# Moving batch 5's routing weights to the GpSimd path and re-timing the last router tiles around the start of the expert loop

A Trainium2 kernel in raw Bass, reviewed for correctness before it was run.

## The reference

~~~python
import numpy as np
import jax
import jax.numpy as jnp
def _softmax(x, axis=-1):
    return jax.nn.softmax(x, axis=axis)
def _gelu(x):
    return jax.nn.gelu(x, approximate=True)
def _silu(x):
    return jax.nn.silu(x)
def _sigmoid(x):
    return jax.nn.sigmoid(x)
def _layernorm(x, axis=-1, eps=1e-05):
    m = jnp.mean(x, axis=axis, keepdims=True)
    v = jnp.var(x, axis=axis, keepdims=True)
    return (x - m) / jnp.sqrt(v + eps)
def _scatter_add(tgt, idx, src, axis=0):
    return tgt.at[idx].add(src)
def _segment_sum(src, seg, n):
    return jax.ops.segment_sum(src, seg, n)
kernel_name = 'mk_flamingo_gated_d1_seqx_r4_4e5f4d'
def setup_inputs(seed: int=0):
    np.random.seed(seed)
    _w = jnp.asarray
    def _rec_inputs():
        import jax
        import jax.numpy as jnp
        _rk = jax.random.key(seed)
        x = -0.000125 + 0.9999 * jax.random.normal(jax.random.fold_in(_rk, 1), (8, 256, 512), jnp.float32)
        _lenS = 256 - jax.random.randint(jax.random.fold_in(_rk, 7), (8,), 0, max(1, 256 // 4) + 1, jnp.int32)
        _lenS2 = 256 - jax.random.randint(jax.random.fold_in(_rk, 8), (8,), 0, max(1, 256 // 4) + 1, jnp.int32)
        _ctx_2048P = jax.random.normal(jax.random.fold_in(_rk, 11), (8, 16, 512), jnp.float32)
        _ctx_2048c = jax.random.dirichlet(jax.random.fold_in(_rk, 511), 0.3 * jnp.ones((16,), jnp.float32), (8, 256))
        _ctx_2048t = jnp.einsum('bsk,bkd->bsd', _ctx_2048c, _ctx_2048P)
        _ctx_2048t = _ctx_2048t * jax.lax.rsqrt(jnp.mean(jnp.square(_ctx_2048t)) + 1e-12) * 0.953939
        ctx_2048 = -0.000514642 + 1.00011 * (_ctx_2048t + 0.3 * jax.random.normal(jax.random.fold_in(_rk, 611), (8, 256, 512), jnp.float32))
        _validS = jnp.arange(256)[None, :] < _lenS[:, None]
        _validS2 = jnp.arange(256)[None, :] < _lenS2[:, None]
        _causal = jnp.tril(jnp.ones((256, 256), dtype=bool))
        mask_BxS2_bk0 = jnp.logical_not(jnp.broadcast_to(_validS2[:, :], (8, 256)))
        _g = jax.random.normal(jax.random.fold_in(_rk, 9001), (2, 1), jnp.float32)
        _g = jnp.sign(_g) * jnp.maximum(jnp.abs(_g), 1.0) + (_g == 0) * 1.0
        g_xattn = _g[0]
        g_ffn = _g[1]
        return (x, ctx_2048, mask_BxS2_bk0, g_xattn, g_ffn)
    x, ctx_2048, mask_BxS2_bk0, g_xattn, g_ffn = _rec_inputs()
    def _L0_xattn_setup():
        import jax, jax.numpy as jnp
        import numpy as np
        key = jax.random.key(seed)
        k1, k2, k3 = jax.random.split(key, 3)
        B, S, D, M = (8, 512, 512, 128)
        hidden_states = jax.random.normal(k1, (B, S, D), dtype=jnp.float32)
        memory_tokens = jax.random.normal(k2, (B, M, D), dtype=jnp.float32)
        memory_mask = jax.random.randint(k3, (B, M), 0, 2).astype(jnp.bool_)
        return {'hidden_states': hidden_states, 'memory_tokens': memory_tokens, 'memory_mask': memory_mask}
    _L0_xattn_all = _L0_xattn_setup()
    _L0_xattn_in = {k: v for k, v in _L0_xattn_all.items() if k in ()}
    del _L0_xattn_all
    def _L0_ffn_setup():
        import jax, jax.numpy as jnp
        import numpy as np
        HIDDEN = 512
        INTER = 192
        NUM_EXPERTS = 8
        TOP_K = 2
        BATCH, SEQ = (1, 512)
        key = jax.random.key(seed)
        k_x, k_r, k_g, k_u, k_d = jax.random.split(key, 5)
        sH = 1.0 / np.sqrt(HIDDEN)
        sI = 1.0 / np.sqrt(INTER)
        return {'x': jax.random.normal(k_x, (BATCH, SEQ, HIDDEN), dtype=jnp.float32), 'w_router': jax.random.normal(k_r, (NUM_EXPERTS, HIDDEN), dtype=jnp.float32) * sH, 'w_gate': jax.random.normal(k_g, (NUM_EXPERTS, INTER, HIDDEN), dtype=jnp.float32) * sH, 'w_up': jax.random.normal(k_u, (NUM_EXPERTS, INTER, HIDDEN), dtype=jnp.float32) * sH, 'w_down': jax.random.normal(k_d, (NUM_EXPERTS, HIDDEN, INTER), dtype=jnp.float32) * sI}
    _L0_ffn_all = _L0_ffn_setup()
    _L0_ffn_in = {k: v for k, v in _L0_ffn_all.items() if k in ('w_router', 'w_gate', 'w_up', 'w_down')}
    del _L0_ffn_all
    return {'x': x, 'ctx_2048': ctx_2048, 'mask_BxS2_bk0': mask_BxS2_bk0, 'g_xattn': g_xattn, 'g_ffn': g_ffn, 'L0_ffn_w_router': _L0_ffn_in['w_router'], 'L0_ffn_w_gate': _L0_ffn_in['w_gate'], 'L0_ffn_w_up': _L0_ffn_in['w_up'], 'L0_ffn_w_down': _L0_ffn_in['w_down']}
def reference(x, ctx_2048, mask_BxS2_bk0, g_xattn, g_ffn, L0_ffn_w_router, L0_ffn_w_gate, L0_ffn_w_up, L0_ffn_w_down):
    import jax
    import jax.numpy as jnp
    def _L0_xattn_ref(hidden_states, memory_tokens, memory_mask):
        import jax, jax.numpy as jnp
        import numpy as np
        B, S, D = hidden_states.shape
        scale = 1.0 / jnp.sqrt(jnp.asarray(D, hidden_states.dtype))
        scores = jnp.einsum('bsd,bmd->bsm', hidden_states, memory_tokens) * scale
        neg_inf = jnp.asarray(-1e+30, scores.dtype)
        scores = jnp.where(memory_mask[:, None, :], scores, neg_inf)
        attn = jax.nn.softmax(scores, axis=-1)
        readout = jnp.einsum('bsm,bmd->bsd', attn, memory_tokens)
        valid_b = jnp.any(memory_mask, axis=-1)
        out = jnp.where(valid_b[:, None, None], readout, jnp.zeros_like(readout))
        return out
    def _L0_ffn_ref(x, w_router, w_gate, w_up, w_down):
        import jax, jax.numpy as jnp
        import numpy as np
        HIDDEN = 512
        INTER = 192
        NUM_EXPERTS = 8
        TOP_K = 2
        BATCH, SEQ = (1, 512)
        B, S, H = x.shape
        T = B * S
        xt = x.reshape(T, H)
        probs = jax.nn.softmax(xt @ w_router.T, axis=-1)
        top_v, top_i = jax.lax.top_k(probs, TOP_K)
        top_v = top_v / jnp.sum(top_v, axis=-1, keepdims=True)
        comb = jnp.zeros((T, NUM_EXPERTS), dtype=xt.dtype)
        comb = comb.at[jnp.arange(T)[:, None], top_i].add(top_v)
        g = jnp.einsum('th,eih->tei', xt, w_gate)
        u = jnp.einsum('th,eih->tei', xt, w_up)
        act = jax.nn.silu(g) * u
        out = jnp.einsum('tei,ehi,te->th', act, w_down, comb)
        return out.reshape(B, S, H)
    x = x + jnp.tanh(g_xattn[0]) * _L0_xattn_ref(_layernorm(x, axis=-1), ctx_2048, mask_BxS2_bk0)
    x = x + jnp.tanh(g_ffn[0]) * _L0_ffn_ref(_layernorm(x, axis=-1), L0_ffn_w_router, L0_ffn_w_gate, L0_ffn_w_up, L0_ffn_w_down)
    return x
_drawn_inputs = setup_inputs
def setup_inputs(seed=0):
    import zlib
    import numpy as np
    out = dict(_drawn_inputs(seed))
    spreads = {}
    factors = {}
    for name, (base, spread) in spreads.items():
        noise = np.random.default_rng([zlib.crc32(name.encode()), seed]).standard_normal(out[name].shape)
        drawn = base * np.exp(spread * noise) if base else spread * noise
        out[name] = jnp.asarray(drawn.astype(out[name].dtype))
    for name, factor in factors.items():
        out[name] = (out[name] * factor).astype(out[name].dtype)
    return out
~~~

## The kernel before

This version passed the check below.

Parts that the change does not touch are left out, as marked.

~~~python
import concourse.bass as bass
from concourse import mybir
from concourse.alu_op_type import AluOpType as ALU
from contextlib import ExitStack, nullcontext
B, S, D = 8, 256, 512
T = B * S
E, I = 8, 192
NTK = 16
NT = 39
NTP = 40
NF = 2 * T // 128
KC = 4
DW = 520
NB = 7
ROWS = T + 128 * NB
NU = 5 * E
NST = 8
SPLIT = [0, 1, 2] + [2] * 5 + [3, 2, 3, 2, 3, 2, 2]
EV = 2
VS = [(7, 4), (6, 4), (7, 0), (7, 1), (7, 2), (7, 3), (6, 0), (6, 1), (6, 2), (6, 3)]
NV = 5
VA = 3
NA = NU - 2 * NV
EB = 4
NE = 4 * EB - 7
NEP = (NE + 3) // 4 * 4
NL = 32
NXT = 7
EPS = 1e-5
DB = 6
GATHERS = [[6, 7, 8], [], [], [9], [10, 11], [12, 13]] + [[j + 8] for j in range(6, NT - 8)] + [[]] * 8
SIDES = [(2, 2, 5), (2, 2, 3), (1, 1, 2), (1, 1, 2), (2, 2, 2), (2, 2, 3), (1, 3, 4), (2, 1, 4)] + [(0, 0, 0)] * 31
AHEAD = 12
SCALE = float(D) ** -0.5
def flamingo(nc, x, ctxn, ctxt, mask, gates, wr, wgu, wd1, wd2, cst, cstb, out):
    fp32 = mybir.dt.float32
    f32r = mybir.dt.float32r
    bf16 = mybir.dt.bfloat16
    fp16 = mybir.dt.float16
    i32 = mybir.dt.int32
    u32 = mybir.dt.uint32
    ACT = mybir.ActivationFunctionType
    AX = mybir.AxisListType
    x2s = nc.dram_tensor("x2s", [T, DW], fp32, kind="Internal").ap()
    ctx = ExitStack()
    with ctx:
        def sb(name, shape, dt=fp32, where=None):
            return (where or ctx).enter_context(nc.sbuf_tensor(name, shape, dt))
        def pb(name):
            return ctx.enter_context(nc.psum_tensor(name, [128, 512], fp32))
        def sem(name):
            return ctx.enter_context(nc.semaphore(name))
        WGh = sb("WGh", [128, E, KC, 2 * I], f32r)
        WGl = sb("WGl", [128, E, KC, 2 * I], f32r)
        WD1h = sb("WD1h", [128, E, D], f32r)
        WD1l = sb("WD1l", [128, E, D], f32r)
        WD2 = sb("WD2", [128, E, D], f32r)
        WGhf = WGh[:].rearrange("p e k c -> p (e k c)")
        WGlf = WGl[:].rearrange("p e k c -> p (e k c)")
        CS = sb("CS", [128, 525])
        ident = CS[:, 0:128]
        io128 = CS[:, 128:256]
        tv = CS[:, 256:272]
        io8 = CS[:, 272:304].rearrange("p (i k e) -> p i k e", i=2, k=2)
        lte = CS[:, 320:336].rearrange("p (a e) -> p a e", a=2)
        lq = CS[:, 336:337]
        eq = CS[:, 337:338]
        rcol = CS[:, 338:339]
        eps2 = CS[:, 340:341]
        mhalf = CS[:, 341:342]
        io40 = CS[:, 342:382]
        padr = CS[:, 446:486]
        bit = CS[:, 486:516]
        euler = CS[:, 516:517]
        ones64 = CS[:, 382:446]
        CB = sb("CB", [128, 272], bf16)
        tri = CB[:, 0:128]
        onesb = CB[:, 128:256]
        idb = CB[:, 256:264]
        ebr = CB[:, 264:272]
        WR = sb("WR", [128, KC, E])
# ... lines 82 to 88 left out
        nmx = sb("nmx", [128, 16])
        rsum = sb("rsum", [128, 16])
        rinv = sb("rinv", [128, 16])
        GB = sb("GB", [128, 10])
        comb = sb("comb", [128, 16, E])
        OHR = sb("OHR", [128, B + 1, 5, E], bf16)
        OH = OHR[:, :, 0:4, :].rearrange("p b (i k) e -> p b i k e", i=2)
        Rn = OHR[:, :, 4, :]
        ERE = sb("ERE", [1, NEP], i32)
        ERL = sb("ERL", [1, NL], i32)
        IXE = sb("IXE", [128, NEP], i32)
        IXI = sb("IXI", [128, NL], i32)
        IXG = sb("IXG", [128, NL], i32)
        TE = sb("TE", [1, NE - 1])
        ME = sb("ME", [1, NE - 1])
        TV = sb("TV", [1, NE - 1])
        TNE = sb("TNE", [1, 1], i32)
        TN = sb("TN", [1, 2], i32)
        LN = sb("LN", [1, 1], i32)
# ... lines 108 to 110 left out
        WS = sb("WS", [128, 2, 512])
        TA = sb("TA", [128, 4, 128], fp16)
        TB = sb("TB", [128, 4, 128], fp16)
# ... lines 114 to 141 left out
        TF = Y2T[0:1, 1, 0:30]
        TW = Y2T[0:1, 1, 32:62]
        ML = Y2T[0:1, 1, 64:94]
        EJ = sb("EJ", [128, NTP, E])
# ... lines 146 to 148 left out
        X = sb("X", [128, NXT, D], where=a)
        CT = sb("CT", [128, 2, KC, S], where=a)
        CX = sb("CX", [128, 2, 2, D], where=a)
        XL = sb("XL", [128, D], where=a)
        XLT = sb("XLT", [128, 2, KC, 128], where=a)
        P = sb("P", [128, 2, S], where=a)
        PT = sb("PT", [128, 2, 2, 128], where=a)
# ... lines 156 to 158 left out
        NX = 6
        XG = sb("XG", [128, NX, DW], where=b_)
# ... lines 161 to 163 left out
        SG = sb("SG", [128, 2, I], where=b_)
        H = sb("H", [128, 2, 256], where=b_)
# ... lines 166 to 168 left out
        YT = sb("YT", [128, 5, D], where=b_)
        b_.close()
        A0, A1, S0, S1, PO, PL, PC, PTB = [pb(n) for n in ("A0", "A1", "S0", "S1", "PO", "PL", "PC", "PTB")]
        SC = [S0, S1]
# ... lines 173 to 286 left out
        STEPS = NTK + 9
# ... lines 288 to 362 left out
        def _(pool):
# ... lines 364 to 383 left out
            def lov(u):
# ... lines 385 to 388 left out
                last[0] = (s_wx, n)
            def odds(b):
                pool.wait_ge(s_dd, b - DB + 1)
                pool.wait_ge(s_cb, b - 1)
                pool.tensor_tensor(out=e2[:, b % 2, :, 0], in0=euler.to_broadcast([128, 2]), in1=dd[:, :, 0], op=ALU.pow)\
                    .then_inc(s_e2, 1)
                last[0] = (s_e2, b + 1)
            def gather(j):
                if j >= NX:
                    pool.wait_ge(s_tx, j - NX + 1)
                    pool.wait_ge(s_cj, j - NX + 1)
                rows, at = (x2s[0:EB * S, :], IXE[:, j:j + 1]) if j < NE else (x2s, IXG[:, j - NE:j - NE + 1])
                pool.indirect_dma_start(out=XG[:, xg(j), :], out_offset=None, in_=rows,
                                        in_offset=bass.IndirectOffsetOnAxis(ap=at, axis=0))\
                    .then_inc(s_g[j % NX], 16)
            def landed(j):
                pool.wait_ge(s_add[j % NB], 16 * (j // NB + 1))
            def stored(*tiles):
                pool.wait_ge(s_y2, max(tiles) + 1)
                for k in tiles:
                    pool.wait_ge(s_so[k % NXT], 16 * (k // NXT + 1))
            def fence(j):
                bits, i = (early, j - 1) if j < NE else (turns[(j - NE - 1) // 15], (j - NE - 1) % 15)
                with pool.If((bits & (1 << i)) != 0):
                    landed(j - 1)
            rstd(mv1, 0, rs1, s_st1, s_rs1)
            rstd(mv1, 1, rs1, s_st1, s_rs1)
            for s in range(NTK + 1):
                for u in units(s - 1)[0:1]:
                    lo(u)
                if 0 <= s - 3:
                    rstd(mv2, s - 3, rs2, s_st2, s_rs2)
                for u in units(s - 1)[1:]:
                    lo(u)
                if s + 2 < NTK:
                    rstd(mv1, s + 2, rs1, s_st1, s_rs1)
                if VA <= s < VA + NV:
                    lov(NA + NV + s - VA)
            pool.wait_ge(s_ixe, 1)
            pool.wait_ge(s_sy[0], 16 * EB)
            pool.wait_ge(s_sy[1], 16 * EB)
            pool.wait_ge(s_scb[0], 16 * EB)
            stored(9, 10)
            gather(0)
            stored(11)
            gather(1)
            stored(12)
            gather(2)
            rstd(mv2, 14, rs2, s_st2, s_rs2)
            stored(13)
            gather(3)
            rstd(mv2, 15, rs2, s_st2, s_rs2)
            odds(6)
            stored(14, 15)
            for j in range(4, NX):
                gather(j)
            pool.wait_ge(s_tne, 1)
            early = pool.value_load(TNE[0:1, 0:1], min_val=0, max_val=(1 << 13) - 1)
            live = None
            for j in range(NT):
                with lives(pool, live, j):
                    if j == 1:
                        odds(7)
                    pool.wait_ge(s_y, j + 1)
                    if j >= 2:
                        landed(j - 2)
                    if j == NE:
                        landed(j - 1)
                    elif j:
                        fence(j)
                    to = IXE[:, j:j + 1] if j < NE else IXI[:, j - NE:j - NE + 1]
                    pool.indirect_dma_start(out=out, out_offset=bass.IndirectOffsetOnAxis(ap=to, axis=0),
                                            in_=yt(j), in_offset=None, compute_op=ALU.add)\
                        .then_inc(s_add[j % NB], 16)
                    if j + NX == NE:
                        pool.wait_ge(s_ixg, 1)
                        pool.wait_ge(s_sy[0], 16 * 8)
                        pool.wait_ge(s_sy[1], 16 * 8)
                        pool.wait_ge(s_scb[1], 16 * (B - EB))
                    for g in GATHERS[j]:
                        gather(g)
                    if j == NE - 1:
                        pool.wait_ge(s_tn, 1)
                        pool.wait_ge(s_ixi, 1)
                        turns = [pool.value_load(TN[0:1, g:g + 1], min_val=0, max_val=(1 << 15) - 1)
                                 for g in range(2)]
                        live = tiles_of(pool)
        @block.scalar
        def _(act):
            def store_y2(k):
                act.wait_ge(s_y2, k + 1)
                act.dma_start(rows(x2s, k)[:, 0:D], Y2[:, k % 2, :]).then_inc(s_sy[k % 2], 16)
            def store_x2(k):
                act.wait_ge(s_x2, k + 1)
                act.dma_start(rows(out, k), X[:, k % NXT, :]).then_inc(s_so[k % NXT], 16)
            act.wait_ge(s_m, 32)
            act.activation(gt[:, :], gr[:, :], ACT.Tanh).then_inc(s_gt, 1)
            def ev1(k):
                act.wait_ge(s_t1, k + 1)
                if k >= 2:
                    act.wait_ge(s_sc, k - 1)
                act.activation(XLT[:, k % 2, :, :], A0[:, :].rearrange("p (k c) -> p k c", k=KC), ACT.Copy, scale=SCALE)\
                    .then_inc(s_xt, 1)
            def exp(k):
                act.wait_ge(s_mx, k + 1)
                if k >= 2:
                    act.wait_ge(s_tp, k - 1)
                act.activation(P[:, k % 2, :], SC[k % 2][:, 0:S], ACT.Exp, bias=nmx[:, k:k + 1],
                               accum_out=rsum[:, k:k + 1]).then_inc(s_ex, 1)
            def evp(k):
                act.wait_ge(s_tp, k + 1)
                if k >= 2:
# ... lines 501 to 503 left out
                act.activation(PT[:, k % 2, :, :], SC[k % 2][:, 256:512].rearrange("p (k c) -> p k c", k=2),
                               ACT.Copy, scale=GB[:, k // 2:k // 2 + 1]).then_inc(s_pt, 1)
            def ev2(k):
                act.wait_ge(s_t2, k + 1)
                if k >= 1:
# ... lines 509 to 524 left out
            def hi(u):
                act.wait_ge(s_ws[u % NST], 16 * (u // NST + 1))
                act.activation(wunit(u)[2], wunit(u)[1], ACT.Copy).then_inc(s_wh, 1)
            def weigh(b):
                act.wait_ge(s_lc, b + 1)
                if b >= 2:
# ... lines 531 to 535 left out
                act.activation(den[:, b % 2, :, :], e2[:, b % 2, :, :], ACT.Identity, bias=ones64[:, 0:1])\
                    .then_inc(s_den, 1)
            def xhi(j):
                act.wait_ge(s_tx, j + 1)
                if j >= 2:
                    act.wait_ge(s_gu, j - 1)
                act.activation(XTh[:, j % 2, :, :], A0[:, :].rearrange("p (k c) -> p k c", k=KC),
                               ACT.Copy).then_inc(s_xh, 1)
            def silu(j):
                act.wait_ge(s_gu, j + 1)
                if j >= 2:
                    act.wait_ge(s_h, j - 1)
                act.activation(SG[:, j % 2, :], SC[j % 2][:, 0:I], ACT.Silu).then_inc(s_sg, 1)
            def hhi(j):
                act.wait_ge(s_th, j + 1)
                if j >= 2:
                    act.wait_ge(s_dn, j - 1)
                act.activation(HTh[:, j % 2, :, :], SC[j % 2][:, 0:256].rearrange("p (k c) -> p k c", k=2),
                               ACT.Copy).then_inc(s_hh, 1)
            def yev(j):
                act.wait_ge(s_dn, j + 1)
                act.wait_ge(s_cj, j + 1)
                if j >= NB:
                    act.wait_ge(s_add[j % NB], 16 * (j // NB))
                act.activation(yt(j), PO[:, :], ACT.Copy, scale=cj[:, j % 4:j % 4 + 1])\
                    .then_inc(s_y, 1)
            xln(0)
            for s in range(NTK + 1):
                if 0 <= s - 4 < NTK:
                    ev2(s - 4)
                if s < NTK:
                    ev1(s)
                if s + 1 < NTK:
                    xln(s + 1)
                if s == NTK:
                    evp(s - 2)
                if 0 <= s - 4:
                    store_y2(s - 4)
                if 0 <= s - 3:
                    store_x2(s - 3)
                if 0 <= s - 2 < NTK - 2:
                    evp(s - 2)
                if s >= 7 and s % 2 == 1 and (s - 7) // 2 < B:
                    weigh((s - 7) // 2)
                if 0 <= s - 3 < NTK:
                    x2ln(s - 3)
                if 0 <= s - 1 < NTK:
                    exp(s - 1)
                for u in units(s):
                    hi(u)
            evp(15)
            ev2(13)
            store_y2(13)
            weigh(5)
            act.activation(rsum[:, 0:1], rinv[:, 0:1], ACT.Silu)
            store_x2(14)
            x2ln(14)
            store_y2(14)
            xhi(0)
            ev2(14)
            store_x2(15)
            x2ln(15)
            store_y2(15)
            live = None
            for j in range(NT):
                with lives(act, live, j):
                    silu(j)
                    if j == AHEAD:
                        live = tiles_of(act)
                    if j + 1 < NT:
                        xhi(j + 1)
                    if j == 0:
                        ev2(15)
                    if j >= 1:
                        yev(j - 1)
                    hhi(j)
                    if j == 7:
                        act.wait_ge(s_ejp, 1)
                        act.wait_ge(s_er, 1)
                        act.activation(EJ[:, NE:NT, :],
                                       PL[:, 64:64 + (NT - NE) * E].rearrange("p (j e) -> p j e", e=E), ACT.Copy,
                                       scale=GB[:, 8:9]).then_inc(s_ej, 1)
            for j in range(NF, NT + 1):
                with act.If(live == j):
                    yev(j - 1)
        @block.vector
        def _(dve):
            chain = [0]
            def link(ins):
                chain[0] += 1
                ins.then_inc(s_d, 1)
                dve.wait_ge(s_d, chain[0])
            dve.memset(OHR[:, :, :, :], 0.0).then_inc(s_oh0, 1)
            dve.memset(mb[:, :], 0.0)
            dve.memset(sel[:, :], 0.0)
            link(dve.memset(gv[:, :], 0.0))
            def mark(ins):
                chain[0] += 1
                ins.then_inc(s_d, 1)
                return chain[0]
            def need(n):
                dve.wait_ge(s_d, n)
            def stats(src, mv, k, s_out):
                n = mark(dve.bn_stats(st[:, k % 2, :], src))
                yield
                need(n)
                n = mark(dve.bn_aggr(mv[:, k, :], st[:, k % 2, :]))
                yield
                need(n)
                dve.tensor_scalar(mv[:, k, 1:2], mv[:, k, 1:2], EPS, None, ALU.add).then_inc(s_out, 1)
                yield
            def st1(k):
                dve.wait_ge(s_x[k % NXT], 16 * (k // NXT + 1))
                yield from stats(X[:, k % NXT, :], mv1, k, s_st1)
            def nbias(mv, rs, nb, k, s_in, s_out):
                dve.wait_ge(s_in, k + 1)
                dve.tensor_scalar(nb[:, k:k + 1], mv[:, k, 0:1], rs[:, k:k + 1], -1.0, ALU.mult, ALU.mult)\
                    .then_inc(s_out, 1)
                yield
            def rowmax(k):
                dve.wait_ge(s_sc, k + 1)
                dve.reduce_max(nmx[:, k:k + 1], SC[k % 2][:, 0:S], AX.X, negate=True).then_inc(s_mx, 1)
                yield
                yield
            done = {}
            def norm(k):
                if k == 0:
# ... lines 663 to 665 left out
                dve.wait_ge(s_ex, k + 1)
                done[k] = mark(dve.reciprocal(rinv[:, k:k + 1], rsum[:, k:k + 1]))
                yield
                yield
            def x2(k):
                need(done[k])
                dve.wait_ge(s_pv, k + 1)
                xt = X[:, k % NXT, :]
                dve.scalar_tensor_tensor(out=xt, in0=PO[:, :], scalar=rinv[:, k:k + 1], in1=xt,
                                         op0=ALU.mult, op1=ALU.add).then_inc(s_x2, 1)
                yield
# ... lines 677 to 687 left out
            def low_v(u):
# ... lines 689 to 692 left out
                yield
            def top2(b):
                dve.wait_ge(s_rt, 2 * b + 2)
                if b:
                    dve.wait_ge(s_e2, min(b, DB))
                for i in range(2):
                    n = mark(dve.max(out=mx[:, i, :], in_=PL[:, 8 * i:8 * i + 8]))
# ... lines 700 to 706 left out
                yield
                if b >= DB:
                    if b > DB:
                        dve.wait_ge(s_e2, b)
                    dve.tensor_tensor(dd[:, :, :], mx[:, :, 1:2], mx[:, :, 0:1], ALU.subtract).then_inc(s_dd, 1)
                    yield
                if b == 0:
                    dve.wait_ge(s_io, 1)
                if 2 <= b < DB:
                    dve.wait_ge(s_tab, b - 1)
                dve.wait_ge(s_lc, b + 1)
                dve.tensor_tensor(OH[:, b, :, :, :], iop if b < DB else io8, ix[:, :, 0:2].unsqueeze(3).to_broadcast([128, 2, 2, E]),
                                  ALU.is_equal).then_inc(s_hot, 1)
                yield
# ... lines 721 to 726 left out
                yield
            def slots(b):
                dve.wait_ge(s_cum, b + 1)
                n = mark(dve.tensor_tensor(pr, OH[:, b, :, :, :],
# ... lines 731 to 750 left out
                for i in range(2):
                    for k in range(2):
                        dve.tensor_scalar(TB[:, 2 * i + k, :], ioh, rr[:, i, k:k + 1],
                                          tv[:, 2 * b + i:2 * b + i + 1], ALU.is_equal, ALU.mult).then_inc(s_oh, 1)
                        yield
            def coefs(b):
                e, c, p = (e2[:, b % 2, :, :], ccp, pcp) if b < EB else (e2[:, b % 2, :, :], cc[:, :, :], pc[:, :, :, :])
                if b < EB:
                    dve.wait_ge(s_cum, b + 1)
                if b < DB:
                    dve.wait_ge(s_den, b + 1)
                else:
# ... lines 763 to 814 left out
            def queue(*parts):
                for p in parts:
                    yield from p
            side = []
            def weave(main, every):
                def step():
                    while side:
                        if next(side[0], side) is not side:
                            return
                        side.pop(0)
                wait = 0
                for _ in main:
                    for _ in range(wait):
                        step()
                    wait = 2 if every else 1
                while every > 1 and side:
                    step()
            for _ in st1(0):
# ... lines 833 to 854 left out
            def first_experts():
# ... lines 856 to 866 left out
                yield
            def taken():
                dve.wait_ge(s_ere, 1)
                n = mark(dve.tensor_tensor(TE[:, :], ERE[:, 1:NE], ERE[:, 0:NE - 1], ALU.not_equal))
# ... lines 871 to 967 left out
                                  HTh[:, j % 2, :, :].bitcast(fp32), ALU.subtract).then_inc(s_hl, 1)
            def coef(j):
                if j >= 4:
                    dve.wait_ge(s_y, j - 3)
                link(dve.tensor_tensor(cj8[:, j % 2, :], XG[:, xg(j), D:DW], EJ[:, j, :], ALU.mult))
                dve.reduce_sum(cj[:, j % 4:j % 4 + 1], cj8[:, j % 2, :], AX.X).then_inc(s_cj, 1)
            for s in range(NTK + 1):
                main = []
                if 0 <= s - 3 < NTK:
                    main.append(x2(s - 3))
                if s == NTK:
                    main.append(table())
                if s + 2 < NTK:
                    main.append(st1(s + 2))
                if 0 <= s - 3 < NTK:
                    main.append(nbias(mv2, rs2, nb2, s - 3, s_rs2, s_nb2))
                if 0 <= s - 1 < NTK:
                    main.append(rowmax(s - 1))
                if s == NTK:
                    main.append(first_rows())
                if VA <= s < VA + NV:
                    main.append(round_v(NA + NV + s - VA))
                    main.append(round_v(NA + s - VA))
                if s + 2 < NTK:
                    main.append(nbias(mv1, rs1, nb1, s + 2, s_rs1, s_nb1))
                if 0 <= s - 1 < NTK:
                    main.append(norm(s - 1))
                if VA <= s < VA + NV:
                    main.append(low_v(NA + s - VA))
                if s == NTK:
                    main.append(first_experts())
                if s == NTK:
                    side.append(coefs(EB))
                if s >= 6 and s % 2 == 0:
                    side.append(top2((s - 6) // 2))
                if s >= 8 and s % 2 == 0 and s < NTK:
                    side.append(slots((s - 8) // 2))
                    side.append(coefs((s - 8) // 2))
                if s == 2 * EB + 7:
                    side.append(whole())
                weave(queue(*main), s >= 2 * EB + 6)
            def steps(n):
                for _ in range(n):
                    while side and next(side[0], side) is side:
                        side.pop(0)
            def first_xlo():
                xlo(0)
                yield
            side += [slots(4)]
            weave(queue(x2(14), nbias(mv2, rs2, nb2, 14, s_rs2, s_nb2)), False)
            side += [coefs(5), top2(6), taken()]
            weave(queue(x2(15), nbias(mv2, rs2, nb2, 15, s_rs2, s_nb2), first_xlo()), 2)
            side += [slots(5), coefs(6),
                     braid(slots(6), queue(top2(7), coefs(7))),
                     braid(slots(7), left()), last_tiles()]
            live = None
            for j in range(NT):
                with lives(dve, live, j):
                    mul(j)
                    if j == AHEAD:
                        live = tiles_of(dve)
                    steps(SIDES[j][0])
                    if j + 1 < NT:
                        xlo(j + 1)
                    dve.wait_ge(s_g[j % NX], 16 * (j // NX + 1))
                    if j == NE:
                        dve.wait_ge(s_ej, 1)
                    coef(j)
                    steps(SIDES[j][1])
                    hlo(j)
                    steps(SIDES[j][2])
        @block.tensor
        def _(pe):
            def warm(n, m=CB[:, 0:128]):
                for _ in range(n):
                    pe.matmul(S0[:, 0:128], m, m, start=True, stop=True)
            def t1(k):
                pe.wait_ge(s_xl, k + 1)
                if k:
                    pe.wait_ge(s_xt, k)
                for c in range(KC):
                    m = pe.transpose(A0[:, 128 * c:128 * c + 128], XL[:, 128 * c:128 * c + 128], ident)
                m.then_inc(s_t1, 1)
            def tp(k):
                pe.wait_ge(s_ex, k + 1)
                for c in range(2):
                    m = pe.transpose(SC[k % 2][:, 256 + 128 * c:384 + 128 * c],
                                     P[:, k % 2, 128 * c:128 * c + 128], ident)
                m.then_inc(s_tp, 1)
            def score(k):
                b = k // 2
                pe.wait_ge(s_xt, k + 1)
                pe.wait_ge(s_ct[b % 2], 16 * (b // 2 + 1))
                if k >= 2:
                    pe.wait_ge(s_pt, k - 1)
                pe.matmul(SC[k % 2][:, 0:S], idb[:, b:b + 1].to_broadcast([128, 128]), mb[:, :], start=True, stop=False)
                for c in range(KC):
                    m = pe.matmul(SC[k % 2][:, 0:S], XLT[:, k % 2, c, :], CT[:, b % 2, c, :],
                                  start=False, stop=(c == KC - 1))
                m.then_inc(s_sc, 1)
            def pv(k):
                b = k // 2
                pe.wait_ge(s_pt, k + 1)
# ... lines 1071 to 1075 left out
                m.then_inc(s_pv, 1)
            def t2(k):
                pe.wait_ge(s_y2, k + 1)
                if k:
# ... lines 1080 to 1082 left out
                m.then_inc(s_t2, 1)
            def rt(k):
                pe.wait_ge(s_y2t, k + 1)
                b, i = k // 2, k % 2
# ... lines 1087 to 1146 left out
            for s in range(NTK):
# ... lines 1148 to 1164 left out
                if s >= 4:
                    rt(s - 4)
                if s >= 2:
                    pv(s - 2)
                if s >= 3:
                    t2(s - 3)
                if s >= 7 and s % 2 == 1 and s < 2 * EB + 7:
                    cum((s - 7) // 2)
# ... lines 1173 to 1179 left out
            cum(4)
            rt(12)
            t2(13)
            def experts(j, numbers, i):
                found = nc.values_load_multi_w_load_instructions(
                    numbers[0:1, i:i + 4], engines=[mybir.EngineType.PE], min_val=0, max_val=E - 1,
                    skip_runtime_bounds_check_because="each is a column number below E, picked by a one-hot product")[1]
                return {j + i: found[i] for i in range(4)}
            def tx(j):
                pe.wait_ge(s_g[j % NX], 16 * (j // NX + 1))
                if j:
                    pe.wait_ge(s_xlo, j)
                for c in range(KC):
                    m = pe.transpose(A0[:, 128 * c:128 * c + 128],
                                     XG[:, xg(j), 128 * c:128 * c + 128], ident)
                m.then_inc(s_tx, 1)
            def gu(j, e):
                if j >= 2:
                    pe.wait_ge(s_hl, j - 1)
                o = SC[j % 2][:, 0:2 * I]
                pe.wait_ge(s_xh, j + 1)
                for c in range(KC):
                    pe.matmul(o, XTh[:, j % 2, c, :], WGh[:, bass.ds(e, 1), c, :], start=(c == 0), stop=False)
                    pe.matmul(o, XTh[:, j % 2, c, :], WGl[:, bass.ds(e, 1), c, :], start=False, stop=False)
                pe.wait_ge(s_xlo, j + 1)
                for c in range(KC):
                    m = pe.matmul(o, XTl[:, j % 2, c, :], WGh[:, bass.ds(e, 1), c, :], start=False, stop=(c == KC - 1))
                m.then_inc(s_gu, 1)
            def th(j):
                pe.wait_ge(s_h, j + 1)
                o = SC[j % 2]
                for c in range(2):
                    m = pe.transpose(o[:, 128 * c:128 * c + 128], H[:, j % 2, 128 * c:128 * c + 128], ident)
                m.then_inc(s_th, 1)
            def down(j, e):
                o = PO[:, :]
                if j:
                    pe.wait_ge(s_y, j)
                else:
                    pe.wait_ge(s_x2, NTK)
                pe.wait_ge(s_hh, j + 1)
                pe.matmul(o, HTh[:, j % 2, 0, :], WD1h[:, bass.ds(e, 1), :], start=True, stop=False)
                pe.matmul(o, HTh[:, j % 2, 0, :], WD1l[:, bass.ds(e, 1), :], start=False, stop=False)
                pe.matmul(o, HTh[:, j % 2, 1, :], WD2[:, bass.ds(e, 1), :], start=False, stop=False)
                pe.wait_ge(s_hl, j + 1)
                pe.matmul(o, HTl[:, j % 2, 0, :], WD1h[:, bass.ds(e, 1), :], start=False, stop=False)
                pe.matmul(o, HTl[:, j % 2, 1, :], WD2[:, bass.ds(e, 1), :], start=False, stop=True)\
                    .then_inc(s_dn, 1)
            pe.wait_ge(s_ere, 1)
            own, live = experts(0, ERE, 0), None
            pv(15)
            rt(13)
            pe.wait_ge(s_ixe, 1)
            pe.wait_ge(s_eje, 1)
            pe.wait_ge(s_inc, 1)
            tx(0)
            t2(14)
            for j in range(NT):
                with lives(pe, live, j):
                    if j == 0:
                        pe.wait_ge(s_wl, NA)
                        pe.wait_ge(s_wv, NV)
                        pe.wait_ge(s_wx, NV)
                    gu(j, own[j])
                    if j + 1 < NT:
                        tx(j + 1)
                    if j == 0:
                        t2(15)
                        rt(14)
                        cum(5)
                    if j == 2:
                        tab(5)
                        cum(6)
                    if j == 4:
                        cum(7)
                    if j == 5:
                        tab(6)
                    if j == 6:
                        last_list()
                        tab(7)
                    if j % 2 == 1 and 2 * j + 2 < NEP:
                        own.update(experts(2 * j + 2, ERE, 2 * j + 2))
                    if j == NE - 1:
                        pe.wait_ge(s_er, 1)
                    if j >= NE - 1 and (j - NE) % 2 == 1 and 2 * (j - NE) + 2 < NT - NE:
                        i = 2 * (j - NE) + 2
                        own.update(experts(NE + i, ERL, i))
                    if j == AHEAD + NT - NF:
                        live = tiles_of(pe)
                    if j >= 1:
                        down(j - 1, own[j - 1])
                    if j == 1:
                        rt(15)
                    if j == 6:
                        last_rows()
                    th(j)
                    if j == 0:
                        tab(4)
            for j in range(NF, NT + 1):
                with pe.If(live == j):
                    down(j - 1, own[j - 1])
def _consts():
    import numpy as np
    c = np.zeros((128, 525), np.float32)
    p = np.arange(128)
    c[:, 0:128] = np.eye(128)
    c[:, 128:256] = p[None, :]
    for k in range(16):
        c[:, 256 + k] = (k // 2) * 256 + 2 * p + k % 2 - 2048
    c[:, 272:304] = np.tile(np.arange(8), 4)[None, :]
    c[:, 320:328] = np.arange(8)[None, :] < (p // 16)[:, None]
    c[:, 328:336] = np.arange(8)[None, :] == (p // 16)[:, None]
    c[:, 336] = p % 16
    c[:, 337] = p // 16
    c[:, 338] = p
    c[:, 341] = -0.5
    c[:, 342:382] = np.arange(40)[None, :]
    c[:, 382:446] = 1.0
    c[:, 446:486] = p[:, None] + 128 * (np.arange(40) % NB)[None, :]
    c[:, 486:516] = 2.0 ** (np.arange(30) % 15)[None, :]
    c[:, 516] = np.e
    return c
def kernel(**inputs):
    import numpy as np
    import concourse.bacc as bacc
    from concourse.bass_utils import run_bass_kernel_spmd
    g = {k: np.asarray(v) for k, v in inputs.items()}
    x = np.ascontiguousarray(g["x"].reshape(B, 128, 2, D))
    ctx = g["ctx_2048"].reshape(B, 128, 2, D)
    ctxn = np.ascontiguousarray(ctx)
    ctxt = np.ascontiguousarray(ctx.reshape(B, 128, 2, KC, 128).transpose(0, 4, 3, 2, 1).reshape(B, 128, KC, S))
    mask = np.ascontiguousarray(g["mask_BxS2_bk0"].reshape(B, 128, 2).transpose(0, 2, 1))
    gates = np.concatenate([g["g_xattn"].reshape(1, 1), g["g_ffn"].reshape(1, 1)], axis=1)
    gates = np.ascontiguousarray(np.repeat(gates, B, axis=0))
    wr = np.ascontiguousarray(g["L0_ffn_w_router"].reshape(E, KC, 128).transpose(2, 1, 0))
    wgu = np.concatenate([g["L0_ffn_w_gate"], g["L0_ffn_w_up"]], axis=1)
    wgu = wgu.reshape(E, 2 * I, KC, 128).transpose(3, 0, 2, 1).reshape(128, 24, 512)
    wgu = np.ascontiguousarray(wgu.transpose(1, 0, 2))
    wd = g["L0_ffn_w_down"].transpose(0, 2, 1)
    wd1 = np.ascontiguousarray(wd[:, 0:128, :])
    wd2 = np.ascontiguousarray(np.concatenate([wd[:, 128:192, :], wd[:, 128:192, :]], axis=1))
    cb = np.zeros((128, 272), np.float32)
    cb[:, 0:128] = np.triu(np.ones((128, 128)), 1)
    cb[:, 128:256] = 1.0
    cb[0:8, 256:264] = np.eye(8)
    cb[:, 264:272] = np.arange(8) * 16
    bf = mybir.dt.np(mybir.dt.bfloat16)
    arrays = {
        "x": x, "ctxn": ctxn, "ctxt": ctxt, "mask": mask.reshape(B, S), "gates": gates, "wr": wr,
# ... lines 1329 to 1332 left out
    for name, v in arrays.items():
        feed[f"in_{name}"] = v
        args.append(nc.dram_tensor(f"in_{name}", v.shape, mybir.dt.from_np(v.dtype), kind="ExternalInput").ap())
    args.append(nc.dram_tensor("out_0", (ROWS, D), mybir.dt.float32, kind="ExternalOutput").ap())
# ... lines 1337 to 1340 left out
~~~

## The change

The change shortens the hand-over from the attention phase to the expert phase. With `DB = 5`, batch 5's top-2 weight comes from `odds` on GpSimd instead of `weigh` on ScalarE, so the Silu table can be loaded right after the last Exp. The first expert tile's `xhi(0)`, `tx(0)` and `gu(0)` go ahead of the last router tiles. `rt(13)` to `rt(15)`, `t2(14)`, `t2(15)`, `ev2(14)`, `ev2(15)`, `top2(6)` and `coefs(5)` are spread over the first trips of the expert loop.

~~~diff
--- before.py
+++ after.py
@@ -26,9 +26,9 @@
 NEP = (NE + 3) // 4 * 4
 NL = 32
 NXT = 7
 EPS = 1e-5
-DB = 6
+DB = 5
 GATHERS = [[6, 7, 8], [], [], [9], [10, 11], [12, 13]] + [[j + 8] for j in range(6, NT - 8)] + [[]] * 8
 SIDES = [(2, 2, 5), (2, 2, 3), (1, 1, 2), (1, 1, 2), (2, 2, 2), (2, 2, 3), (1, 3, 4), (2, 1, 4)] + [(0, 0, 0)] * 31
 AHEAD = 12
 SCALE = float(D) ** -0.5
@@ -437,18 +437,20 @@
             rstd(mv2, 14, rs2, s_st2, s_rs2)
             stored(13)
             gather(3)
             rstd(mv2, 15, rs2, s_st2, s_rs2)
-            odds(6)
+            odds(5)
             stored(14, 15)
             for j in range(4, NX):
                 gather(j)
             pool.wait_ge(s_tne, 1)
             early = pool.value_load(TNE[0:1, 0:1], min_val=0, max_val=(1 << 13) - 1)
             live = None
             for j in range(NT):
                 with lives(pool, live, j):
-                    if j == 1:
+                    if j == 0:
+                        odds(6)
+                    if j == 2:
                         odds(7)
                     pool.wait_ge(s_y, j + 1)
                     if j >= 2:
                         landed(j - 2)
@@ -582,18 +584,16 @@
                 if 0 <= s - 1 < NTK:
                     exp(s - 1)
                 for u in units(s):
                     hi(u)
+            act.activation(rsum[:, 0:1], rinv[:, 0:1], ACT.Silu)
             evp(15)
             ev2(13)
             store_y2(13)
-            weigh(5)
-            act.activation(rsum[:, 0:1], rinv[:, 0:1], ACT.Silu)
             store_x2(14)
+            xhi(0)
             x2ln(14)
             store_y2(14)
-            xhi(0)
-            ev2(14)
             store_x2(15)
             x2ln(15)
             store_y2(15)
             live = None
@@ -604,12 +604,14 @@
                         live = tiles_of(act)
                     if j + 1 < NT:
                         xhi(j + 1)
                     if j == 0:
-                        ev2(15)
+                        ev2(14)
                     if j >= 1:
                         yev(j - 1)
                     hhi(j)
+                    if j == 0:
+                        ev2(15)
                     if j == 7:
                         act.wait_ge(s_ejp, 1)
                         act.wait_ge(s_er, 1)
                         act.activation(EJ[:, NE:NT, :],
@@ -1014,11 +1016,11 @@
                 xlo(0)
                 yield
             side += [slots(4)]
             weave(queue(x2(14), nbias(mv2, rs2, nb2, 14, s_rs2, s_nb2)), False)
-            side += [coefs(5), top2(6), taken()]
+            side += [taken()]
             weave(queue(x2(15), nbias(mv2, rs2, nb2, 15, s_rs2, s_nb2), first_xlo()), 2)
-            side += [slots(5), coefs(6),
+            side += [top2(6), slots(5), coefs(5), coefs(6),
                      braid(slots(6), queue(top2(7), coefs(7))),
                      braid(slots(7), left()), last_tiles()]
             live = None
             for j in range(NT):
@@ -1227,14 +1229,12 @@
                     .then_inc(s_dn, 1)
             pe.wait_ge(s_ere, 1)
             own, live = experts(0, ERE, 0), None
             pv(15)
-            rt(13)
             pe.wait_ge(s_ixe, 1)
             pe.wait_ge(s_eje, 1)
             pe.wait_ge(s_inc, 1)
             tx(0)
-            t2(14)
             for j in range(NT):
                 with lives(pe, live, j):
                     if j == 0:
                         pe.wait_ge(s_wl, NA)
@@ -1243,10 +1243,10 @@
                     gu(j, own[j])
                     if j + 1 < NT:
                         tx(j + 1)
                     if j == 0:
-                        t2(15)
-                        rt(14)
+                        rt(13)
+                        t2(14)
                         cum(5)
                     if j == 2:
                         tab(5)
                         cum(6)
@@ -1267,15 +1267,18 @@
                     if j == AHEAD + NT - NF:
                         live = tiles_of(pe)
                     if j >= 1:
                         down(j - 1, own[j - 1])
-                    if j == 1:
+                    if j == 2:
                         rt(15)
                     if j == 6:
                         last_rows()
                     th(j)
                     if j == 0:
+                        t2(15)
                         tab(4)
+                    if j == 1:
+                        rt(14)
             for j in range(NF, NT + 1):
                 with pe.If(live == j):
                     down(j - 1, own[j - 1])
 def _consts():
~~~

## The check

The check is the build for the chip, then a run in the instruction-level simulator with its race detector on. The run must end, and the outputs must be finite and agree with the reference within bounds. The ways it can end:

A. it passes
B. a data race: two accesses to the same memory (SBUF, PSUM or DRAM) that nothing orders, a PSUM bank conflict among them
C. a semaphore race: a wait that different increments can meet, or an increment or clear that is not ordered with a wait and can change what the wait sees
D. deadlock or hang: instructions wait on each other for ever, whether the build finds the cycle, the simulator stops, or the run times out
E. NaN or inf turns up in an output or on the way
F. wrong values: finite, but they differ from the reference by more than the check allows
G. a read of memory that was never written or still holds another tile's data, or an access out of bounds
H. the build refuses the kernel: no space, an operand or instruction that the hardware rules do not allow, or a check of the builder such as low-precision accumulation
I. the chip stops the program with an error

## The review, before the run

**Weights with DB = 5.** ScalarE's loop runs `weigh(0..4)` at s = 7, 9, 11, 13, 15, and GpSimd runs `odds(5..7)`, so `s_e2` still reaches 8.
- Increment order holds. `odds(5)` waits for `s_dd` ≥ 1 from `top2(5)`, which waited for `s_e2` ≥ min(5, 5).
- `dd` is overwritten by `top2(6)` only after `s_e2` ≥ 6, and by `top2(7)` only after ≥ 7.
- `e2` slot 1 is free for `odds(5)`: `s_cb` ≥ 4 means `coefs(3)` has finished, and it waited for `s_den` ≥ 4.
- `top2(5)` now reads `io8` in SBUF, so dropping its `s_tab` wait is consistent.

**Silu preload.** It overwrites `rsum[:, 0:1]` and reads `rinv[:, 0:1]`. ScalarE has already passed `store_x2(0)`, which follows `norm(0)` and `x2(0)`. No Exp follows the preload; the remaining Copy evacuations need no anchor function.

**`xhi(0)` before `x2ln(14)`.** `tx(0)` needs gather 0, `t2(13)` and `pv(15)`. None of these needs `x2ln(14)`. `gu(0)` and `gu(1)` reuse S0 and S1 only after `xhi(0)`, which follows `evp(15)`. Safe.

**Trip 0.** PE runs `gu(0)`, `tx(1)`, `rt(13)`, `t2(14)`, `cum(5)`, `th(0)`, `t2(15)`, `tab(4)`. ScalarE runs `silu(0)`, `xhi(1)`, `ev2(14)`, `hhi(0)`, `ev2(15)`. Up to `hhi(0)` this resolves: `ev2(13)` feeds `rt(13)`, and `t2(14)` feeds `ev2(14)`.

**`ev2(15)` against `rt(14)`: least trust.** `Y2T` appears to have one buffer. `Y2T[0:1, 1, 0:30]` fits a [128, KC, 128] shape, and `ev2` begins its reuse wait at `if k >= 1:`, whereas the double-buffered stages use `k >= 2`. The body is not shown. The wait that fits is `s_rt` ≥ k, because `rt(k-1)` reads what `ev2(k)` overwrites. `ev2(15)` then needs `s_rt` ≥ 15, which means `rt(14)`.

The old code issued `rt(14)` on PE in trip 0, before `th(0)`. Now it comes after `th(1)` in trip 1. The cycle is:
1. ScalarE stands at `ev2(15)`, the end of trip 0, waiting for `rt(14)`.
2. PE reaches `rt(14)` only after `th(1)`, which does `pe.wait_ge(s_h, j + 1)`, that is `s_h` ≥ 2.
3. `s_h` reaches 2 with DVE's `mul(1)`, which needs `silu(1)`.
4. `silu(1)` is ScalarE's first instruction of trip 1, queued behind `ev2(15)`.

ScalarE waits for PE, PE for DVE, and DVE for ScalarE. Without that wait, `ev2(15)` would overwrite `Y2T` under `rt(14)` and race instead. Only a double-buffered `Y2T` escapes.

**DVE side work: second doubt.** `top2(6)` and `coefs(5)` used to be drained before the loop by the `weave(..., 2)` call. They are now in the list fed by `SIDES`, which is unchanged. It grants 9+7+4+4+6+7+8+7 = 52 steps, then zero from j = 8.

Fixed PE deadlines did not move:
- `tab(5)` precedes `th(2)`, so all of `slots(5)` must be issued within the 18 steps before `hlo(2)`. `top2(6)` now comes first.
- `tab(6)` precedes `th(5)`, which allows 34 steps.
- `tab(7)` precedes `th(6)`, which allows 41 steps.

The two added generators cost roughly ten steps or more. Unless the old schedule had that much slack, PE waits for one-hots queued behind an `hlo` that itself needs PE. Work left in `last_tiles()` after step 52 would never be issued at all, so later waits would hang too.

**GpSimd.** `odds(6)` at j = 0 needs `top2(6)` and `coefs(4)`. `odds(7)` at j = 2 follows `gather(8)`, which needs `coef(2)`, and `s_y` ≥ 2. Both are reachable if DVE and PE advance. Gathers 6 to 8 are issued at j = 0, so expert tiles through 8 have inputs.

**Numerics.** `odds` was already used for batches 6 and 7, so batch 5 should agree equally well.

Chances: A 13%, B 4%, C 2%, D 77%, E 1%, F 1%, G 1%, H 1%, I 0%.

Forecast: D.

## The result

The version deadlocked.

~~~text
DeadlockException: Deadlock detected!
simulate(): machine quiescent with 23 timeline(s) still parked — deadlock:
  core 0 I-1602: parked on SemWait { wait: SyncWait { sync_type: semaphore, id: 147, ant_name: Some("s_rt"), wait_mode: sem_ge_imm, wait_value: Some(15), wait_reg: None }, receive_overhead_ns: 8 }
  core 0 I-1604: parked on DeviceAcquire { device: Engine { engine: Activation, component: WAIT_STAGE }, role: OTHER, parts: DeviceParts { mask: 65535, mode: 0 } }
  core 0 I-1606: parked on DeviceAcquire { device: Engine { engine: Activation, component: WAIT_STAGE }, role: OTHER, parts: DeviceParts { mask: 65535, mode: 0 } }
  core 0 I-198: parked on SemWait { wait: SyncWait { sync_type: semaphore, id: 158, ant_name: Some("s_cb"), wait_mode: sem_ge_imm, wait_value: Some(6), wait_reg: None }, receive_overhead_ns: 0 }
  core 0 I-2879: parked on SemWait { wait: SyncWait { sync_type: semaphore, id: 215, ant_name: Some("s_sg"), wait_mode: sem_ge_imm, wait_value: Some(2), wait_reg: None }, receive_overhead_ns: 7 }
  core 0 I-2880: parked on DeviceAcquire { device: Engine { engine: DVE, component: WAIT_STAGE }, role: OTHER, parts: DeviceParts { mask: 65535, mode: 0 } }
  core 0 I-2882: parked on DeviceAcquire { device: Engine { engine: DVE, component: WAIT_STAGE }, role: OTHER, parts: DeviceParts { mask: 65535, mode: 0 } }
  core 0 I-2884: parked on DeviceAcquire { device: Engine { engine: DVE, component: WAIT_STAGE }, role: OTHER, parts: DeviceParts { mask: 65535, mode: 0 } }
  core 0 I-2886: parked on DeviceAcquire { device: Engine { engine: DVE, component: WAIT_STAGE }, role: OTHER, parts: DeviceParts { mask: 65535, mode: 0 } }
  core 0 I-2888: parked on DeviceAcquire { device: Engine { engine: DVE, component: WAIT_STAGE }, role: OTHER, parts: DeviceParts { mask: 65535, mode: 0 } }
  core 0 I-2890: parked on DeviceAcquire { device: Engine { engine: DVE, component: WAIT_STAGE }, role: OTHER, parts: DeviceParts { mask: 65535, mode: 0 } }
  core 0 I-2892: parked on DeviceAcquire { device: Engine { engine: DVE, component: WAIT_STAGE }, role: OTHER, parts: DeviceParts { mask: 65535, mode: 0 } }
  core 0 I-2894: parked on DeviceAcquire { device: Engine { engine: DVE, component: WAIT_STAGE }, role: OTHER, parts: DeviceParts { mask: 65535, mode: 0 } }
  core 0 I-2899: parked on DeviceAcquire { device: Engine { engine: DVE, component: ISSUE_QUEUE }, role: OTHER, parts: DeviceParts { mask: 65535, mode: 0 } }
  core 0 I-4339: parked on DeviceAcquire { device: Engine { engine: PE, component: WAI
~~~

## The repair

A later version passed the same check. Against the failing version:

~~~diff
--- before.py
+++ after.py
@@ -23,19 +23,19 @@
 NA = NU - 2 * NV
 EB = 4
 NE = 4 * EB - 7
 NEP = (NE + 3) // 4 * 4
 NL = 32
 NXT = 7
 EPS = 1e-5
 DB = 5
 GATHERS = [[6, 7, 8], [], [], [9], [10, 11], [12, 13]] + [[j + 8] for j in range(6, NT - 8)] + [[]] * 8
-SIDES = [(2, 2, 5), (2, 2, 3), (1, 1, 2), (1, 1, 2), (2, 2, 2), (2, 2, 3), (1, 3, 4), (2, 1, 4)] + [(0, 0, 0)] * 31
+SIDES = [(4, 3, 6), (3, 3, 4), (2, 2, 3), (2, 2, 2), (2, 2, 2), (2, 2, 3), (1, 3, 4), (2, 1, 4)] + [(0, 0, 0)] * 31
 AHEAD = 12
 SCALE = float(D) ** -0.5
 def flamingo(nc, x, ctxn, ctxt, mask, gates, wr, wgu, wd1, wd2, cst, cstb, out):
     fp32 = mybir.dt.float32
     f32r = mybir.dt.float32r
     bf16 = mybir.dt.bfloat16
     fp16 = mybir.dt.float16
     i32 = mybir.dt.int32
     u32 = mybir.dt.uint32
@@ -598,25 +598,23 @@
             store_y2(15)
             live = None
             for j in range(NT):
                 with lives(act, live, j):
                     silu(j)
                     if j == AHEAD:
                         live = tiles_of(act)
                     if j + 1 < NT:
                         xhi(j + 1)
-                    if j == 0:
-                        ev2(14)
+                    if j < 2:
+                        ev2(14 + j)
                     if j >= 1:
                         yev(j - 1)
                     hhi(j)
-                    if j == 0:
-                        ev2(15)
                     if j == 7:
                         act.wait_ge(s_ejp, 1)
                         act.wait_ge(s_er, 1)
                         act.activation(EJ[:, NE:NT, :],
                                        PL[:, 64:64 + (NT - NE) * E].rearrange("p (j e) -> p j e", e=E), ACT.Copy,
                                        scale=GB[:, 8:9]).then_inc(s_ej, 1)
             for j in range(NF, NT + 1):
                 with act.If(live == j):
                     yev(j - 1)
@@ -1013,20 +1011,20 @@
                     while side and next(side[0], side) is side:
                         side.pop(0)
             def first_xlo():
                 xlo(0)
                 yield
             side += [slots(4)]
             weave(queue(x2(14), nbias(mv2, rs2, nb2, 14, s_rs2, s_nb2)), False)
             side += [taken()]
             weave(queue(x2(15), nbias(mv2, rs2, nb2, 15, s_rs2, s_nb2), first_xlo()), 2)
-            side += [top2(6), slots(5), coefs(5), coefs(6),
-                     braid(slots(6), queue(top2(7), coefs(7))),
+            side += [top2(6), slots(5), coefs(5),
+                     braid(slots(6), queue(top2(7), coefs(6), coefs(7))),
                      braid(slots(7), left()), last_tiles()]
             live = None
             for j in range(NT):
                 with lives(dve, live, j):
                     mul(j)
                     if j == AHEAD:
                         live = tiles_of(dve)
                     steps(SIDES[j][0])
                     if j + 1 < NT:
@@ -1262,28 +1260,26 @@
                     if j == NE - 1:
                         pe.wait_ge(s_er, 1)
                     if j >= NE - 1 and (j - NE) % 2 == 1 and 2 * (j - NE) + 2 < NT - NE:
                         i = 2 * (j - NE) + 2
                         own.update(experts(NE + i, ERL, i))
                     if j == AHEAD + NT - NF:
                         live = tiles_of(pe)
                     if j >= 1:
                         down(j - 1, own[j - 1])
-                    if j == 2:
-                        rt(15)
+                    if j in (1, 2):
+                        rt(13 + j)
                     if j == 6:
                         last_rows()
                     th(j)
                     if j == 0:
                         t2(15)
                         tab(4)
-                    if j == 1:
-                        rt(14)
             for j in range(NF, NT + 1):
                 with pe.If(live == j):
                     down(j - 1, own[j - 1])
 def _consts():
     import numpy as np
     c = np.zeros((128, 525), np.float32)
     p = np.arange(128)
     c[:, 0:128] = np.eye(128)
     c[:, 128:256] = p[None, :]
~~~

## Which parts matter

Each of these was run through the same check:

- the repair without its part at lines 1022 to 1023 (from `side += [top2(6), slots(5), coefs(5), coefs(6),`) of the failing version: passed the check
- the repair without its part at lines 612 to 613 (from `if j == 0:`) of the failing version: failed with a data race ("RaceCondition: Single-core race (core 0) / WRITE(Y2T) without proper synchronization with prior op WRITE(Y2T) which is Activation instruction #179, but this WRITE is only synchronized with Activation instructions through #178. / Prior Instruction I-1602 : ACT Activation wait:S[s_rt]>=15 out=[dt.float32@Y2T_set:[[512, 128], [1, 512]]] in=[dt.float32@A1_set:[[512, 128], [1, 512]], 0, 1, 0] func=ActivationFunctionType.Copy  update:S[s_y2t]++1")
- the repair without its part at lines 1279 to 1280 (from `if j == 1:`) of the failing version: failed with a data race ("RaceCondition: Single-core race (core 0) / WRITE(Y2T) without proper synchronization with prior op READ(Y2T) which is PE instruction #487, but this WRITE is only synchronized with PE instructions through #484. / Prior Instruction I-4365 :  PE Matmult wait:S[s_lc]>=7 out=[dt.float32@PL_set:[[512, 128], [1, 8]]] in=[dt.float32@WR_set:[[32, 128], [1, 8]], dt.float32@Y2T_set:[[512, 128], [1, 128]]] start_tensor_calc=True stop_tensor_calc=False tile_size=(128, 128) tile_position=(0, 0) ")
- only the part of the repair at lines 32 to 32 (from `SIDES = [(2, 2, 5), (2, 2, 3), (1, 1, 2), (1, 1, 2), (2, 2, 2), (2, 2,`) of the failing version: deadlocked, as before
- only the part of the repair at lines 607 to 608 (from `if j == 0:`) of the failing version: deadlocked, as before
- only the part of the repair at lines 612 to 613 (from `if j == 0:`) of the failing version: deadlocked, as before

## Why

**The fault.** Two lines now stand in orders that need each other: `ev2(15)` at the end of ScalarE's trip 0, and `rt(14)` after `th(j)` in PE's trip 1.

Code order in the failing version:
- ScalarE, trip 0: `silu(0)`, `xhi(1)`, `ev2(14)`, `hhi(0)`, `ev2(15)`. Trip 1 begins with `silu(1)`.
- PE, trip 0: `gu(0)`, `tx(1)`, `rt(13)`, `t2(14)`, `cum(5)`, `th(0)`, `t2(15)`, `tab(4)`. Trip 1: `gu(1)`, `tx(2)`, `down(0)`, `th(1)`, `rt(14)`.

The first parked instruction, I-1602, waits for `s_rt` ≥ 15. The race text of a later run prints it as an Activation Copy from A1_set into Y2T_set that increments `s_y2t`, so it is an `ev2`. `top2(b)` waits for `2 * b + 2`, so each `rt` adds one and the 15th is `rt(14)`. This is `ev2(15)`, kept from overwriting Y2T before `rt(14)` has read it. The printed access covers a whole 512-element row, so there is one buffer.

`rt(14)` stands after `th(1)`, which waits for `s_h` ≥ 2. That comes from DVE's trip 1. DVE's I-2879 is parked on `s_sg` ≥ 2, and `silu(1)` makes that second increment. `silu(1)` stands behind `ev2(15)`. The cycle is `ev2(15)` → `rt(14)` → `th(1)` → DVE → `silu(1)` → `ev2(15)`.

The version before had `rt(14)` ahead of `th(0)`, so `ev2(15)` could be released before any trip-1 work.

I-198, parked on `s_cb` ≥ 6, is a follower. It is not `odds(7)`: `pool.wait_ge(s_y, j + 1)` stands before that in trips 0 and 1, and `yev(0)` lies behind `ev2(15)`. Its code is not printed.

**The repair.** It makes two moves. Lines 607 and 612 put `ev2(15)` into trip 1, behind `silu(1)`. Lines 1271 and 1279 put `rt(14)` ahead of `th(1)`. The `s_rt` wait stays, so this is a cure and not a silenced check. By count either move alone breaks the cycle: `th(1)` no longer needs anything behind `ev2(15)`, or `rt(14)` no longer needs `th(1)`. Neither was run alone.

The part runs need care, because each move is two parts:
- Without the part at 612, `ev2(15)` runs twice, and the tool reports a write of Y2T after the write of I-1602. There the first `ev2(15)` still stood at the end of trip 0 with `rt(14)` ahead of `th(1)`, and the reported race is past that wait. That supports the claim that moving `rt(14)` breaks this cycle.
- Without the part at 1279, `rt(14)` runs twice and one reading is not ordered with a later write of Y2T.
- Only 607 leaves `ev2(15)` at the end of trip 0, so the cycle stays.
- Only 612 removes `ev2(15)` altogether. By count `rt(15)` then waits for ever on `s_y2t` ≥ 16, which is a different deadlock.

So the two races come from doubled operations and are not the original fault.

Lines 1022 to 1023, the place of `coefs(6)`, are not needed for the cure: the repair passes without them.

**Not settled.** `SIDES` alone does not cure the deadlock. Whether it is also needed is not run. It raises the steps from 52 to 64, and those before `hlo(2)` from 18 to 27, which suits `top2(6)` being queued ahead of `slots(5)`. The failing run stops before that could show. The smallest repair by count is either move alone, with the new `SIDES`; not run. PE's own parked wait is cut off in the message, and the body that raises `s_h` is left out.

## On a chip

The kernel would hang on a chip too. The Trainium skill's PSUM page gives ScalarE and VectorE strict FIFO queues and has matmuls start in program order, so neither `silu(1)` nor `rt(14)` can overtake; its page on debugging hangs names unsatisfiable semaphore waits as a usual cause. No chip run is shown.

## The review in hindsight

The review forecast the right letter with the right cycle. The deciding step was to infer, from `if k >= 1:` in `ev2` and from the shape that `Y2T[0:1, 1, 0:30]` fits, that `ev2(15)` must wait for `s_rt` ≥ 15. It then placed `rt(14)` after `th(1)` on PE and `silu(1)` behind `ev2(15)` on ScalarE. The first parked instruction confirms the wait value, and I-2879's `s_sg` ≥ 2 confirms the DVE link.

It also saw that without the wait the same order would be a race on `Y2T`.

Its second doubt, the unchanged `SIDES`, is neither confirmed nor refuted. The repair does enlarge it, but the failing run stopped earlier and the repair without that part was not run.

## What to carry to other kernels

When a step of one software pipeline is moved into another loop, write out every engine's new order around it and follow each single-buffer reuse wait to the instruction that releases it. If that releaser stands behind work that needs a later instruction of the waiting engine, the engines deadlock, however correct each wait is. When single parts of a repair are tested, check first whether a part is half of a move: here two of the part runs did `ev2(15)` or `rt(14)` twice and ended in races of their own, and another left `ev2(15)` out.
